# A change to a kernel

A Trainium2 kernel in raw Bass. Each change is traced through the code before it is run; then its result is given, and at the end why.

## The inputs

The reference program's inputs, by name, type and shape:

~~~text
x: float32 [128, 128, 2048]
cond_128: float32 [128, 128]
fside_S_0: float32 [128]
L0_cond_W0: float32 [128, 128]
L0_cond_b0: float32 [128]
L0_cond_W1: float32 [128, 128]
L0_cond_b1: float32 [128]
L0_cond_W2: float32 [128, 8]
L0_cond_b2: float32 [8]
L0_cond_weight: float32 [8, 128, 128, 1]
L0_cond_bias_k: float32 [8, 128]
L1_cond_weight: float32 [128, 32, 9]
L1_cond_c_weight: float32 [128, 128]
L2_cond_W0: float32 [128, 128]
L2_cond_b0: float32 [128]
L2_cond_W1: float32 [128, 128]
L2_cond_b1: float32 [128]
L2_cond_W2: float32 [128, 8]
L2_cond_b2: float32 [8]
L2_cond_weight: float32 [8, 128, 128, 1]
L2_cond_bias_k: float32 [8, 128]
L3_cond_weight: float32 [128, 32, 9]
L3_cond_c_weight: float32 [128, 128]
~~~

## The kernel

This version passes the check below.

~~~python
import concourse.bass as bass
from concourse import mybir
from contextlib import ExitStack
def build_cond_resid(nc, x, small, mix_w, mix_b, conv_w, consts, scratch, out):
    fp32 = mybir.dt.float32
    f32r = mybir.dt.float32r
    ALU = mybir.AluOpType
    ACT = mybir.ActivationFunctionType
    AX_X = mybir.AxisListType.X
    B, C, T = x.shape
    PH = 4
    G = 4
    CG = C // G
    N = T // PH
    OFF = 3
    K = mix_b.shape[0]
    NL = 4
    HALO = N + 2
    SHIFTS = OFF * PH
    HIGH, LOW = 0, 1
    DENSE = range(PH - 1, SHIFTS - PH + 1)
    SPARSE = (((10, 2, 2), (0, 0, 1), (9, 1, 1)),
              ((1, 0, 2), (2, 2, 1), (11, 3, 1)),
              ((2, 0, 2), (9, 2, 2)))
    MIXES, CONVS = (0, 2), (1, 3)
    FIRST = 5 * 128 + 4 + 4 * K
    COLUMN, WIDTH = (0, 1, G + 1, G + 2), (1, G, 1, G)
    ctx = ExitStack()
    with ctx:
        def sb(name, shape, dt=fp32):
            return ctx.enter_context(nc.sbuf_tensor(name, shape, dt))
        def sem(name):
            return ctx.enter_context(nc.semaphore(name))
        x_t = sb("x_t", [128, G, N])
        y1 = sb("y1", [128, 2, PH, HALO], f32r)
        y1_full = sb("y1_full", [128, PH, HALO])
        y2 = sb("y2", [128, 2, G, N], f32r)
        y3 = sb("y3", [128, 2, PH, HALO], f32r)
        y3_full = sb("y3_full", [128, PH, HALO])
        o_ph = sb("o_ph", [128, G, N])
        o_ch = sb("o_ch", [128, PH, N])
        o_t = sb("o_t", [128, T])
        mix_sb = {l: sb(f"mix_sb{l}", [128, C, K + 1]) for l in MIXES}
        prod = {l: sb(f"prod{l}", [128, C, K + 1]) for l in MIXES}
        m_sum = {l: sb(f"m_sum{l}", [128, C]) for l in MIXES}
        m_own = sb("m_own", [128, 2, C], f32r)
        m_parts = sb("m_parts", [128, G, 2, C], f32r)
        bias = [sb(f"bias{l}", [128, WIDTH[l]]) for l in range(NL)]
        conv_raw = {l: sb(f"conv_raw{l}", [128, SHIFTS * 128]) for l in CONVS}
        conv_parts = {l: sb(f"conv_parts{l}", [128, 2, len(DENSE), 128], f32r) for l in CONVS}
        bias_table = sb("bias_table", [128, B, sum(WIDTH)])
        att_table = sb("att_table", [128, B, len(MIXES), K + 1])
        att_first = sb("att_first", [128, len(MIXES), K + 1])
        ps = ctx.enter_context(nc.psum_tensor("ps", [128, 8, N], fp32))
        consts_sb = sb("consts_sb", [128, 160])
        ident = consts_sb[:, 0:128]
        ident_g = consts_sb[:, 128:160]
        def flat(tile, pattern):
            return tile[:].rearrange(f"lane {pattern} -> lane ({pattern})")
        room = sb("room", [128, small.shape[1]])
        taken = [0]
        def part_of(shape):
            width = 1
            for n in shape[1:]:
                width *= n
            first = taken[0]
            taken[0] += width
            view = room[0:shape[0], first:first + width]
            names = "abcd"[:len(shape) - 1]
            return view if len(shape) == 2 else view.rearrange(
                f"p ({' '.join(names)}) -> p {' '.join(names)}", **dict(zip(names, shape[1:])))
        emb_sb = part_of([128, B])
        mlp_w_sb = part_of([128, 4, 128])
        mlp_b_sb = part_of([128, 4])
        w2_sb = part_of([128, 2, K])
        b2_sb = part_of([128, 2, K])
        assert taken[0] == FIRST
        ctx_w_sb = part_of([128, 2, G, 128])
        side_sb = part_of([128, G])
        assert taken[0] == small.shape[1]
        mix_b_sb = sb("mix_b_sb", [K, 2, 128])
        hidden0 = sb("hidden0", [128, 2, B])
        hidden1 = sb("hidden1", [128, 2, B])
        att_sb = sb("att_sb", [128, 2, K])
        att_t = sb("att_t", [K, 2, B])
        logits = sb("logits", [128, 2, K])
        expo = sb("expo", [128, 2, K])
        top, neg_max, total, inv = (sb(n, [128, 2]) for n in ("top", "neg_max", "total", "inv"))
        spare = sb("spare", [128, 1])
        first_in, ctx_in, mix_b_in = sem("first_in"), sem("ctx_in"), sem("mix_b_in")
        mix_in = {l: sem(f"mix_in{l}") for l in MIXES}
        conv_in = {l: sem(f"conv_in{l}") for l in CONVS}
        hid0_mm, ctx_mm, hid1_mm = sem("hid0_mm"), sem("ctx_mm"), sem("hid1_mm")
        logit_mm, att_mm, att_t_mm, mix_b_mm = sem("logit_mm"), sem("att_mm"), sem("att_t_mm"), sem("mix_b_mm")
        hid0_set, hid1_set, expo_set = sem("hid0_set"), sem("hid1_set"), sem("expo_set")
        conv_high_set, mix_b_read = sem("conv_high_set"), sem("mix_b_read")
        table_act, table_dve = sem("table_act"), sem("table_dve")
        dve_chain = sem("dve_chain")
        logits_set, ctx_read, att_set = sem("logits_set"), sem("ctx_read"), sem("att_set")
        att_t_set = sem("att_t_set")
        conv_ident_set, conv_set = sem("conv_ident_set"), sem("conv_set")
        scaled = {l: sem(f"scaled{l}") for l in MIXES}
        summed = {l: sem(f"summed{l}") for l in MIXES}
        own_high, own_set, stored = sem("own_high"), sem("own_set"), sem("stored")
        att_first_mm, att_first_set = sem("att_first_mm"), sem("att_first_set")
        filler_set = sem("filler_set")
        spare_set, ones_set, zeros_set = sem("spare_set"), sem("ones_set"), sem("zeros_set")
        x_in = sem("x_in")
        m_in = sem("m_in")
        shuffled = [sem(f"shuffled{p}") for p in range(PH)]
        out_done = sem("out_done")
        mm = [sem(f"mm{l}") for l in range(NL)]
        full_first = sem("full_first")
        high_set = [sem(f"high_set{l}") for l in range(3)]
        low_set = [sem(f"low_set{l}") for l in range(3)]
        phases_set = sem("phases_set")
        in_time_set = sem("in_time_set")
        regroup_mm = sem("regroup_mm")
        last_set = [sem(f"last_set{q}") for q in range(G)]
        bias_set = [sem(f"bias_set{l}") for l in range(NL)]
        def steps(step):
            for i in range(3):
                step(i, False)
        def last_steps(step):
            for i in range(B - 2, B + 2):
                step(i, False)
        def has(i, inner, lag):
            return inner or 0 <= i - lag < B
        def nth(j, k):
            return 4 * j + k + 1
        def is_last(i):
            return i - 2 == B - 1
        def by_phase(q):
            return ps[:, q, :].rearrange("c (m p) -> c p m", p=PH)
        def last_in_time(q, half):
            rows, part = slice(64 * half, 64 * half + 64), slice(q * N // PH, (q + 1) * N // PH)
            return x_t[rows, q, :].rearrange("c (n p) -> c n p", p=PH), ps[rows, 0:PH, part].rearrange("c p n -> c n p")
        def segment(tile, q):
            return tile[:, :, 1 + q * (N // PH):1 + (q + 1) * (N // PH)]
        def conv_dense(layer):
            return conv_raw[layer][:, DENSE[0] * 128:(DENSE[-1] + 1) * 128]
        block = ctx.enter_context(nc.Block())
        @block.sync
        def _(sp):
            def load_x(j):
                sp.dma_start(flat(x_t, "q n"), x[j]).then_inc(x_in, 16)
            def store_matrix(j):
                sp.wait_ge(own_set, j + 1)
                sp.dma_start(scratch[bass.ds(j, 1)].rearrange("s c w o -> (s c) (w o)"),
                             flat(m_own, "w o").bitcast(fp32)).then_inc(stored, 16)
            def load_matrix(j, first):
                if not first:
                    sp.wait_ge(mm[2], 4 * j)
                sp.wait_ge(stored, 16 * j + 16)
                for q in range(G):
                    sp.dma_start(m_parts[CG * q:CG * (q + 1)].rearrange("c g w o -> c g (w o)").bitcast(fp32),
                                 scratch[bass.ds(j, 1)].rearrange("s (g c) w o -> (s c) g (w o)", g=G)).then_inc(m_in, 16)
            def shuffle(j, g):
                sp.wait_ge(phases_set, nth(j, g))
                for p in range(PH):
                    sp.dma_start(o_ch[CG * g:CG * (g + 1), p, :], o_ph[CG * p:CG * (p + 1), g, :]).then_inc(shuffled[p], 16)
            sp.dma_start(room[:, 0:FIRST], small[:, 0:FIRST]).then_inc(first_in, 16)
            sp.dma_start(consts_sb[:], consts).then_inc(first_in, 16)
            sp.dma_start(mix_b_sb[:], mix_b).then_inc(mix_b_in, 16)
            sp.dma_start(mix_sb[0][:], mix_w[0]).then_inc(mix_in[0], 16)
            load_x(0)
            sp.dma_start(conv_raw[1][:], conv_w[0]).then_inc(conv_in[1], 16)
            sp.dma_start(room[:, FIRST:], small[:, FIRST:]).then_inc(ctx_in, 16)
            sp.dma_start(mix_sb[2][:], mix_w[1]).then_inc(mix_in[2], 16)
            sp.dma_start(conv_raw[3][:], conv_w[1]).then_inc(conv_in[3], 16)
            def step(i, inner):
                moves = has(i, inner, 2) and (inner or not is_last(i))
                if has(i, inner, 0) and has(i, inner, -1):
                    sp.wait_ge(mm[0], 4 * (i + 1))
                    load_x(i + 1)
                if has(i, inner, 3):
                    sp.wait_ge(in_time_set, 4 * (i - 2))
                    sp.dma_start(out[i - 3], o_t[:]).then_inc(out_done, 16)
                if moves:
                    for g in range(G // 2):
                        shuffle(i - 2, g)
                if has(i, inner, 0):
                    store_matrix(i)
                if moves:
                    for g in range(G // 2, G):
                        shuffle(i - 2, g)
                if has(i, inner, 0):
                    load_matrix(i, not inner and i == 0)
                if not inner and is_last(i):
                    for q in range(G):
                        sp.wait_ge(last_set[q], 2)
                        sp.dma_start(out[i - 2][:, q * N:(q + 1) * N], x_t[:, q, :]).then_inc(out_done, 16)
            steps(step)
            with sp.Fori(3, B - 2) as i:
                step(i, True)
            last_steps(step)
            sp.wait_ge(out_done, 16 * (B - 1 + G))
        @block.tensor
        def _(pe):
            def keep_busy(times):
                for _ in range(times):
                    nc.tensor.matmul(ps[:, 7, :], y2[:, HIGH, 0, 0:128], y2[:, HIGH, 0, :], start=True, stop=True)
            def att_to_all(l):
                for k in range(K):
                    last = nc.tensor.matmul(ps[:, 6 - 2 * l + k // 4, k % 4 * B:(k % 4 + 1) * B],
                                            att_sb[:, l, k:k + 1].broadcast_to([128, 128]), ident, start=True, stop=True)
                    if k % 4 == 3:
                        last.then_inc(att_mm, 1)
            pe.wait_ge(filler_set, 1)
            keep_busy(7)
            pe.wait_ge(first_in, 32)
            for l in range(2):
                nc.tensor.matmul(ps[:, l, 0:B], mlp_w_sb[:, 2 * l, :], emb_sb, start=True, stop=True).then_inc(hid0_mm, 1)
            keep_busy(1)
            for l in range(2):
                pe.wait_ge(hid0_set, l + 1)
                nc.tensor.matmul(ps[:, 2 + l, 0:B], mlp_w_sb[:, 2 * l + 1, :], hidden0[:, l, :], start=True, stop=True).then_inc(hid1_mm, 1)
            keep_busy(1)
            for l in range(2):
                pe.wait_ge(hid1_set, l + 1)
                nc.tensor.matmul(ps[:, 4 + l, 0:K], hidden1[:, l, :], w2_sb[:, l, :], start=True, stop=True).then_inc(logit_mm, 1)
            keep_busy(3)
            for l in range(2):
                pe.wait_ge(att_set, l + 1)
                nc.tensor.matmul(ps[:, 2 + l, 0:K], ident[:, 0:1].broadcast_to([128, 128]), att_sb[:, l, :],
                                 start=True, stop=True).then_inc(att_first_mm, 1)
            for l in range(2):
                nc.tensor.matmul(ps[0:K, l, 0:B], att_sb[:, l, :], ident, start=True, stop=True).then_inc(att_t_mm, 1)
            att_to_all(0)
            pe.wait_ge(mix_b_in, 16)
            for l in range(2):
                pe.wait_ge(att_t_set, l + 1)
                pe.wait_ge(att_first_set, l + 1)
                nc.tensor.matmul(ps[:, 2 + l, B:2 * B], mix_b_sb[:, l, :], att_t[:, l, :], start=True, stop=True).then_inc(mix_b_mm, 1)
            def side_bias():
                pe.wait_ge(ctx_in, 16)
                pe.wait_ge(full_first, 2)
                for l in range(2):
                    for g in range(G):
                        last = nc.tensor.matmul(ps[:, l, g * B:(g + 1) * B], ctx_w_sb[:, l, g, :], emb_sb, start=True, stop=True)
                    last.then_inc(ctx_mm, 1)
            PASSES = ((HIGH, HIGH), (HIGH, LOW), (LOW, HIGH))
            def first_mix(i, inner):
                pe.wait_ge(summed[0], i + 1)
                pe.wait_ge(x_in, 16 * (i + 1))
                if not inner and i == 0:
                    pe.wait_ge(mix_b_read, 2)
                if not inner and i == 1:
                    pe.wait_ge(ctx_read, 2)
                for q in range(G):
                    if inner or i >= 2:
                        pe.wait_ge(high_set[2], nth(i - 2, q))
                    nc.tensor.matmul(ps[:, q, :], m_sum[0][:], x_t[:, q, :], start=True, stop=True).then_inc(mm[0], 1)
            def second_mix(i, inner):
                pe.wait_ge(m_in, 16 * G * i)
                for g in range(G):
                    pe.wait_ge(low_set[1], nth(i - 1, g))
                    for n, (m, a) in enumerate(PASSES):
                        first, final = g == 0 and n == 0, g == G - 1 and n == len(PASSES) - 1
                        for p in range(PH):
                            rows = slice(CG * p, CG * (p + 1))
                            if first and has(i, inner, 0):
                                pe.wait_ge(high_set[0], nth(i, p))
                            elif first:
                                pe.wait_ge(high_set[2], nth(i - 2, p))
                            ins = nc.tensor.matmul(ps[:, p, :], m_parts[rows, g, m, :], y2[rows, a, g, :], start=first, stop=final)
                            if final:
                                ins.then_inc(mm[2], 1)
            def sparse(layer, src, begins, wait_bank):
                for r, units in enumerate(SPARSE):
                    for t in range(G):
                        rows = slice(CG * t, CG * (t + 1))
                        if r == 0 and begins:
                            wait_bank(t)
                        for s, p, width in units:
                            q, p_in = divmod(s, PH)
                            final = r == len(SPARSE) - 1 and not begins
                            ins = nc.tensor.matmul(ps[CG * p:CG * (p + width), 4 + t, :],
                                                   conv_raw[layer][rows, 128 * s + CG * p:128 * s + CG * (p + width)],
                                                   src[rows, p_in, q:q + N], start=(r == 0 and begins), stop=final)
                            if final:
                                ins.then_inc(mm[1], 1)
            def dense(layer, src, begins, wait_bank):
                order = sorted(DENSE, key=lambda s: (s % PH, s))
                for k, s in enumerate(order):
                    q, p_in = divmod(s, PH)
                    for n, (w, a) in enumerate(PASSES):
                        first = k == 0 and n == 0 and begins
                        final = k == len(order) - 1 and n == len(PASSES) - 1 and not begins
                        for t in range(G):
                            rows = slice(CG * t, CG * (t + 1))
                            if first:
                                wait_bank(t)
                            ins = nc.tensor.matmul(ps[:, 4 + t, :], conv_parts[layer][rows, w, s - DENSE[0], :],
                                                   src[rows, a, p_in, q:q + N], start=first, stop=final)
                            if final:
                                ins.then_inc(mm[3], 1)
            def step(i, inner):
                now, last, before = has(i, inner, 0), has(i, inner, 1), has(i, inner, 2)
                def free3(t):
                    if last:
                        pe.wait_ge(low_set[1], nth(i - 1, t))
                    else:
                        pe.wait_ge(phases_set, nth(i - 3, t))
                def free1(t):
                    if before:
                        pe.wait_ge(phases_set, nth(i - 2, t))
                    elif last:
                        pe.wait_ge(low_set[1], nth(i - 1, t))
                    elif t % 2 == 0:
                        pe.wait_ge(table_act, 2 - t // 2)
                    else:
                        pe.wait_ge(table_dve, 2 - t // 2)
                if now:
                    first_mix(i, inner)
                if not inner and i == 0:
                    att_to_all(1)
                if before:
                    if not inner and i == 2:
                        pe.wait_ge(conv_set, 2)
                    pe.wait_ge(high_set[2], 4 * (i - 1))
                    sparse(3, y3_full, True, free3)
                    pe.wait_ge(low_set[2], 4 * (i - 1))
                    dense(3, y3, False, free3)
                if last:
                    second_mix(i, inner)
                if now:
                    if not inner and i == 0:
                        pe.wait_ge(zeros_set, 1)
                        pe.wait_ge(conv_set, 1)
                    pe.wait_ge(low_set[0], 4 * (i + 1))
                    dense(1, y1, True, free1)
                    if not inner and i == 0:
                        side_bias()
                        pe.wait_ge(full_first, G)
                    sparse(1, y1_full, False, free1)
            def last_regroup():
                pe.wait_ge(phases_set, 4 * B)
                for p in range(PH):
                    for g in range(G):
                        rows = slice(CG * p, CG * (p + 1))
                        nc.tensor.matmul(ps[CG * g:CG * (g + 1), p, :], consts_sb[rows, CG * p:CG * (p + 1)], o_ph[rows, g, :],
                                         start=True, stop=True).then_inc(regroup_mm, 1)
            steps(step)
            with pe.Fori(3, B - 2) as i:
                step(i, True)
            last_steps(step)
            last_regroup()
        @block.scalar
        def _(act):
            act.wait_ge(spare_set, 1)
            nc.scalar.activation(spare[:], spare[:], ACT.Gelu)
            act.wait_ge(first_in, 32)
            for l in range(2):
                act.wait_ge(hid0_mm, l + 1)
                nc.scalar.activation(hidden0[:, l, :], ps[:, l, 0:B], ACT.Gelu, bias=mlp_b_sb[:, 2 * l:2 * l + 1]).then_inc(hid0_set, 1)
            for l in range(2):
                act.wait_ge(hid1_mm, l + 1)
                nc.scalar.activation(hidden1[:, l, :], ps[:, 2 + l, 0:B], ACT.Gelu,
                                     bias=mlp_b_sb[:, 2 * l + 1:2 * l + 2]).then_inc(hid1_set, 1)
            for l in range(2):
                act.wait_ge(logits_set, l + 1)
                nc.scalar.activation(expo[:, l, :], logits[:, l, :], ACT.Exp, bias=neg_max[:, l:l + 1],
                                     accum_out=total[:, l:l + 1]).then_inc(expo_set, 1)
            def conv_high_part(layer):
                act.wait_ge(conv_ident_set, layer // 2 + 1)
                nc.scalar.copy(flat(conv_parts[layer], "w s m")[:, 0:len(DENSE) * 128], conv_dense(layer)).then_inc(conv_high_set, 1)
            def att_rows(bank, l, half):
                act.wait_ge(att_mm, 2 * l + half + 1)
                nc.scalar.copy(att_table[:, :, l, 4 * half:4 * half + 4].rearrange("c j k -> c k j"),
                               ps[:, bank, :].rearrange("c (k j) -> c k j", k=4)).then_inc(table_act, 1)
            def side_bias():
                for l in range(2):
                    act.wait_ge(ctx_mm, l + 1)
                    for g in range(G):
                        last = nc.scalar.activation(bias_table[:, :, COLUMN[2 * l + 1] + g], ps[:, l, g * B:(g + 1) * B],
                                                    ACT.Identity, bias=side_sb[:, g:g + 1])
                    last.then_inc(ctx_read, 1)
            for l in range(2):
                act.wait_ge(att_t_mm, l + 1)
                nc.scalar.copy(att_t[:, l, :], ps[0:K, l, 0:B]).then_inc(att_t_set, 1)
            att_rows(6, 0, 0)
            for l in range(2):
                act.wait_ge(mix_b_mm, l + 1)
                nc.scalar.copy(bias_table[:, :, COLUMN[2 * l]], ps[:, 2 + l, B:2 * B]).then_inc(mix_b_read, 1)
            def high(layer, j, k, src, dst, full=None):
                act.wait_ge(mm[layer], 8 * j + 2 * (k + 1) if layer == 1 else nth(j, k))
                if k == 0:
                    act.wait_ge(bias_set[layer], j + 1)
                column = bias[layer][:, k % WIDTH[layer]:k % WIDTH[layer] + 1]
                if full is not None:
                    nc.scalar.activation(full, src, ACT.Identity, bias=column)
                nc.scalar.activation(dst, src, ACT.Identity, bias=column).then_inc(high_set[layer], 1)
            def full_of_first():
                for q in range(G):
                    act.wait_ge(low_set[0], q + 1)
                    nc.scalar.activation(segment(y1_full, q), by_phase(q), ACT.Identity, bias=bias[0][:, 0:1]).then_inc(full_first, 1)
            def step(i, inner):
                now, last, before = has(i, inner, 0), has(i, inner, 1), has(i, inner, 2)
                if last:
                    if inner or i > 1:
                        act.wait_ge(mm[2], 4 * (i - 1))
                    for g in range(G):
                        high(1, i - 1, g, ps[:, 4 + g, :], y2[:, HIGH, g, :])
                if not inner and i == 0:
                    for q in range(G):
                        high(0, i, q, by_phase(q), segment(y1[:, HIGH], q))
                        if q == 1:
                            conv_high_part(1)
                    att_rows(4, 1, 0)
                    full_of_first()
                    side_bias()
                    conv_high_part(3)
                elif now:
                    act.wait_ge(mm[1], 8 * i)
                    for q in range(G):
                        high(0, i, q, by_phase(q), segment(y1[:, HIGH], q), segment(y1_full, q))
                if before:
                    final = not inner and is_last(i)
                    for g in range(G // 2 if final else G):
                        act.wait_ge(mm[3], nth(i - 2, g))
                        if g == 0:
                            act.wait_ge(bias_set[3], i - 1)
                            if inner or i > 2:
                                for p in range(PH):
                                    act.wait_ge(shuffled[p], 16 * G * (i - 2))
                        nc.scalar.activation(o_ph[:, g, :], ps[:, 4 + g, :], ACT.Identity,
                                             bias=bias[3][:, g:g + 1]).then_inc(phases_set, 1)
                    if final:
                        act.wait_ge(regroup_mm, G * PH)
                        act.wait_ge(mm[0], 4 * B)
                        for q in range(G):
                            dst, src = last_in_time(q, 0)
                            nc.scalar.copy(dst, src).then_inc(last_set[q], 1)
                if last:
                    if inner or i > 1:
                        act.wait_ge(mm[3], 4 * (i - 1))
                    for p in range(PH):
                        high(2, i - 1, p, ps[:, p, :], y3[:, HIGH, p, 1:N + 1], y3_full[:, p, 1:N + 1])
            steps(step)
            with act.Fori(3, B - 2) as i:
                step(i, True)
            last_steps(step)
        @block.vector
        def _(dve):
            chained = [0]
            def chain(ins):
                chained[0] += 1
                ins.then_inc(dve_chain, 1)
                dve.wait_ge(dve_chain, chained[0])
            def conv_low_part(layer):
                dve.wait_ge(conv_high_set, layer // 2 + 1)
                parts = flat(conv_parts[layer], "w s m")
                half = len(DENSE) * 128
                nc.vector.tensor_tensor(parts[:, half:], conv_dense(layer), parts[:, 0:half].bitcast(fp32),
                                        ALU.subtract).then_inc(conv_set, 1)
            def att_rows(bank, l, half):
                dve.wait_ge(att_mm, 2 * l + half + 1)
                nc.vector.tensor_copy(att_table[:, :, l, 4 * half:4 * half + 4].rearrange("c j k -> c k j"),
                                      ps[:, bank, :].rearrange("c (k j) -> c k j", k=4)).then_inc(table_dve, 1)
            def att_of_first(l):
                dve.wait_ge(att_first_mm, l + 1)
                nc.vector.tensor_copy(att_first[:, l, 0:K], ps[:, 2 + l, 0:K]).then_inc(att_first_set, 1)
            def matrix(layer, j, first=False):
                l = layer // 2
                if first:
                    dve.wait_ge(mix_in[layer], 16)
                    dve.wait_ge(ones_set, 1)
                    dve.wait_ge(att_first_set, l + 1)
                    att = att_first[:, l:l + 1, :]
                else:
                    dve.wait_ge(summed[layer], j)
                    att = att_table[:, bass.ds(j, 1), l, :]
                nc.vector.tensor_tensor(prod[layer][:], mix_sb[layer][:], att.broadcast_to([128, C, K + 1]),
                                        ALU.mult).then_inc(scaled[layer], 1)
                dve.wait_ge(scaled[layer], j + 1)
                if layer == 0 and not first:
                    dve.wait_ge(mm[0], 4 * j)
                nc.vector.tensor_reduce(m_sum[layer][:], prod[layer][:], AX_X, ALU.add).then_inc(summed[layer], 1)
            def halves(j, first=False):
                dve.wait_ge(summed[2], j + 1)
                if not first:
                    dve.wait_ge(stored, 16 * j)
                nc.vector.tensor_copy(m_own[:, HIGH], m_sum[2][:]).then_inc(own_high, 1)
                dve.wait_ge(own_high, j + 1)
                nc.vector.tensor_tensor(m_own[:, LOW], m_sum[2][:], m_own[:, HIGH].bitcast(fp32),
                                        ALU.subtract).then_inc(own_set, 1)
            nc.vector.memset(y2[:, HIGH, 0, :].bitcast(fp32), 0.0).then_inc(filler_set, 1)
            dve.wait_ge(first_in, 32)
            for l in range(2):
                dve.wait_ge(logit_mm, l + 1)
                chain(nc.vector.tensor_tensor(logits[:, l, :], ps[:, 4 + l, 0:K], b2_sb[:, l, :], ALU.add))
                chain(nc.vector.reduce_max(top[:, l:l + 1], logits[:, l, :], AX_X))
                nc.vector.tensor_scalar(neg_max[:, l:l + 1], top[:, l:l + 1], -1.0, None, ALU.mult).then_inc(logits_set, 1)
            for l in range(2):
                dve.wait_ge(expo_set, l + 1)
                chain(nc.vector.reciprocal(inv[:, l:l + 1], total[:, l:l + 1]))
                nc.vector.tensor_scalar(att_sb[:, l, :], expo[:, l, :], inv[:, l:l + 1], None, ALU.mult).then_inc(att_set, 1)
            for l in range(2):
                att_of_first(l)
            matrix(0, 0, first=True)
            att_rows(7, 0, 1)
            def low_from_bank(layer, j, k, dst, src, high):
                dve.wait_ge(high_set[layer], nth(j, k))
                nc.vector.scalar_tensor_tensor(out=dst, in0=src, scalar=bias[layer][:, k % WIDTH[layer]:k % WIDTH[layer] + 1],
                                               in1=high.bitcast(fp32), op0=ALU.add, op1=ALU.subtract).then_inc(low_set[layer], 1)
            def low(layer, j, k, dst, full, high):
                dve.wait_ge(high_set[layer], nth(j, k))
                nc.vector.tensor_tensor(dst, full, high.bitcast(fp32), ALU.subtract).then_inc(low_set[layer], 1)
            def step(i, inner):
                now, last = has(i, inner, 0), has(i, inner, 1)
                if last:
                    for g in range(G):
                        low_from_bank(1, i - 1, g, y2[:, LOW, g, :], ps[:, 4 + g, :], y2[:, HIGH, g, :])
                if not inner and i == 0:
                    for q in range(G):
                        low_from_bank(0, i, q, segment(y1[:, LOW], q), by_phase(q), segment(y1[:, HIGH], q))
                        if q == 1:
                            conv_low_part(1)
                    att_rows(5, 1, 1)
                    matrix(2, 0, first=True)
                    halves(0, first=True)
                    dve.wait_ge(table_act, 2)
                    dve.wait_ge(table_dve, 2)
                    matrix(0, 1)
                elif now:
                    if inner or i + 1 < B:
                        matrix(0, i + 1)
                    for q in range(G):
                        low(0, i, q, segment(y1[:, LOW], q), segment(y1_full, q), segment(y1[:, HIGH], q))
                    matrix(2, i)
                    halves(i)
                if not inner and i == 1:
                    conv_low_part(3)
                if not inner and is_last(i):
                    dve.wait_ge(bias_set[3], B)
                    for p in range(PH):
                        dve.wait_ge(shuffled[p], 16 * G * (B - 1))
                    for g in range(G // 2, G):
                        dve.wait_ge(mm[3], nth(i - 2, g))
                        nc.vector.tensor_scalar(o_ph[:, g, :], ps[:, 4 + g, :], bias[3][:, g:g + 1], None, ALU.add).then_inc(phases_set, 1)
                    dve.wait_ge(regroup_mm, G * PH)
                    dve.wait_ge(mm[0], 4 * B)
                    for q in range(G):
                        dst, src = last_in_time(q, 1)
                        nc.vector.tensor_copy(dst, src).then_inc(last_set[q], 1)
                if last:
                    for p in range(PH):
                        low(2, i - 1, p, y3[:, LOW, p, 1:N + 1], y3_full[:, p, 1:N + 1], y3[:, HIGH, p, 1:N + 1])
            steps(step)
            with dve.Fori(3, B - 2) as i:
                step(i, True)
            last_steps(step)
        @block.gpsimd
        def _(pool):
            nc.gpsimd.memset(spare[:], 0.0).then_inc(spare_set, 1)
            nc.gpsimd.memset(att_first[:, :, K:K + 1], 1.0)
            nc.gpsimd.memset(att_table[:, :, :, K:K + 1], 1.0).then_inc(ones_set, 1)
            for beside in (y1, y3):
                nc.gpsimd.memset(beside[:, :, :, 0:HALO:HALO - 1].bitcast(fp32), 0.0)
            for beside in (y1_full, y3_full):
                last = nc.gpsimd.memset(beside[:, :, 0:HALO:HALO - 1], 0.0)
            last.then_inc(zeros_set, 1)
            def conv_identity(layer):
                pool.wait_ge(conv_in[layer], 16)
                shifts = conv_raw[layer][:].rearrange("p (s m) -> p s m", s=SHIFTS)
                for p in range(PH):
                    own = shifts[:, PH + p, CG * p:CG * (p + 1)]
                    last = nc.gpsimd.tensor_tensor(own, own, ident_g, ALU.add)
                last.then_inc(conv_ident_set, 1)
            def set_bias(layer, j):
                nc.gpsimd.tensor_copy(bias[layer][:], bias_table[:, bass.ds(j, 1), COLUMN[layer]:COLUMN[layer] + WIDTH[layer]].rearrange("c j g -> c (j g)")).then_inc(bias_set[layer], 1)
            def in_time(j):
                ov = o_t[:].rearrange("c (n p) -> c p n", p=PH)
                for p in range(PH):
                    nc.gpsimd.tensor_copy(ov[:, p, :], o_ch[:, p, :]).then_inc(in_time_set, 1)
            def step(i, inner):
                now, last, before = has(i, inner, 0), has(i, inner, 1), has(i, inner, 2)
                if now and last:
                    pool.wait_ge(low_set[1], 4 * i)
                    set_bias(1, i)
                if now and (inner or i + 1 < B):
                    if not inner and i == 0:
                        pool.wait_ge(full_first, G)
                    pool.wait_ge(high_set[0], 4 * (i + 1))
                    set_bias(0, i + 1)
                if before and (inner or i - 1 < B):
                    pool.wait_ge(phases_set, 4 * (i - 1))
                    set_bias(3, i - 1)
                if before and (inner or not is_last(i)):
                    if inner or i > 2:
                        pool.wait_ge(out_done, 16 * (i - 2))
                    for p in range(PH):
                        pool.wait_ge(shuffled[p], 16 * G * (i - 1))
                if last and (inner or i < B):
                    pool.wait_ge(high_set[2], 4 * i)
                    set_bias(2, i)
                if before and (inner or not is_last(i)):
                    in_time(i - 2)
            pool.wait_ge(first_in, 32)
            pool.wait_ge(mix_b_read, 2)
            for layer in MIXES:
                set_bias(layer, 0)
            conv_identity(1)
            conv_identity(3)
            pool.wait_ge(ctx_read, 2)
            for layer in CONVS:
                set_bias(layer, 0)
            steps(step)
            with pool.Fori(3, B - 2) as i:
                step(i, True)
            last_steps(step)
def kernel(x, cond_128, fside_S_0, **weights):
    import numpy as np
    import concourse.bacc as bacc
    from concourse.bass_utils import run_bass_kernel_spmd
    dense, conv = ("L0_cond_", "L2_cond_"), ("L1_cond_", "L3_cond_")
    w = {name: np.asarray(a) for name, a in weights.items()}
    x, cond, side = np.asarray(x), np.asarray(cond_128), np.asarray(fside_S_0)
    B, C, T = x.shape
    K = w["L0_cond_bias_k"].shape[0]
    G, PH, SHIFTS = 4, 4, 12
    CG = C // G
    TAPS = w["L1_cond_weight"].shape[2]
    def by_phases(a):
        a = a.reshape(*a.shape[:-1], G, 1, CG)
        return np.broadcast_to(a, (*a.shape[:-2], PH, CG)).reshape(*a.shape[:-2], PH * CG)
    def by_shifts(taps):
        t = np.zeros((G, CG, SHIFTS, PH, CG), taps.dtype)
        v = taps.reshape(G, CG, CG, TAPS)
        for s in range(SHIFTS):
            for p_out in range(PH):
                if 0 <= s - p_out < TAPS:
                    t[:, :, s, p_out, :] = v[:, :, :, s - p_out].transpose(0, 2, 1)
        return t.reshape(G * CG, SHIFTS * PH * CG)
    consts = np.zeros((128, 160), np.float32)
    consts[:, 0:128] = np.eye(128)
    consts[:, 128:160] = np.arange(128)[:, None] % CG == np.arange(CG)
    def mixing(a):
        return np.concatenate([a[..., 0].transpose(2, 1, 0), np.eye(C, dtype=a.dtype)[:, :, None]], axis=2)
    small = [
        cond.T,
        np.stack([w[p + n] for p in dense for n in ("W0", "W1")], axis=1),
        np.stack([w[p + n] for p in dense for n in ("b0", "b1")], axis=1),
        np.stack([w[p + "W2"] for p in dense], axis=1),
        np.broadcast_to(np.stack([w[p + "b2"] for p in dense]), (128, 2, K)),
        np.stack([by_phases(w[p + "c_weight"].T) for p in conv], axis=1),
        by_phases(side).T,
    ]
    arrays = {
        "x": x,
        "small": np.concatenate([a.reshape(128, -1) for a in small], axis=1),
        "mix_w": np.stack([mixing(w[p + "weight"]) for p in dense]),
        "mix_b": np.stack([w[p + "bias_k"] for p in dense], axis=1),
        "conv_w": np.stack([by_shifts(w[p + "weight"]) for p in conv]),
        "consts": consts,
    }
    arrays = {name: np.ascontiguousarray(a) for name, a in arrays.items()}
    nc = bacc.Bacc("TRN2", target_bir_lowering=False, num_devices=1)
    aps = {name: nc.dram_tensor(name, a.shape, mybir.dt.from_np(a.dtype), kind="ExternalInput").ap()
           for name, a in arrays.items()}
    scratch = nc.dram_tensor("mixed", (B, C, 2, C), mybir.dt.float32, kind="Internal").ap()
    out = nc.dram_tensor("out", (B, C, T), mybir.dt.float32, kind="ExternalOutput").ap()
    build_cond_resid(nc, scratch=scratch, out=out, **aps)
    r = run_bass_kernel_spmd(nc, [arrays], core_ids=[0])
    return r.results[0]["out"]
~~~

## The check

Each version is built for the chip and then run in the instruction-level simulator with its race detector on. The run must end, and the outputs must be finite and agree with the reference within bounds. A version can fail by a data race, a semaphore race, a deadlock, NaN or inf, wrong values, a read of memory that it has not written, or a refusal by the build. The simulator fills memory that was never written with NaN and refuses most reads of bytes that still belong to an earlier tile.

## Change 1, to the kernel above

~~~diff
--- before.py
+++ after.py
@@ -19,9 +19,8 @@
     SHIFTS = OFF * PH
     HIGH, LOW = 0, 1
     DENSE = range(PH - 1, SHIFTS - PH + 1)
-    SPARSE = (((10, 2, 2), (0, 0, 1), (9, 1, 1)),
-              ((1, 0, 2), (2, 2, 1), (11, 3, 1)),
-              ((2, 0, 2), (9, 2, 2)))
+    WIDE = (((1, 0, 2), (10, 2, 2)), ((2, 0, 2), (9, 2, 2)))
+    NARROW = (((0, 0, 1), (9, 1, 1), (2, 2, 1), (11, 3, 1)),)
     MIXES, CONVS = (0, 2), (1, 3)
     FIRST = 5 * 128 + 4 + 4 * K
     COLUMN, WIDTH = (0, 1, G + 1, G + 2), (1, G, 1, G)
@@ -37,6 +36,7 @@
         y2 = sb("y2", [128, 2, G, N], f32r)
         y3 = sb("y3", [128, 2, PH, HALO], f32r)
         y3_full = sb("y3_full", [128, PH, HALO])
+        y2_full = sb("y2_full", [128, N])
         o_ph = sb("o_ph", [128, G, N])
         o_ch = sb("o_ch", [128, PH, N])
         o_t = sb("o_t", [128, T])
@@ -110,7 +110,7 @@
         shuffled = [sem(f"shuffled{p}") for p in range(PH)]
         out_done = sem("out_done")
         mm = [sem(f"mm{l}") for l in range(NL)]
-        full_first = sem("full_first")
+        full_set = [sem(f"full_set{l}") for l in range(3)]
         high_set = [sem(f"high_set{l}") for l in range(3)]
         low_set = [sem(f"low_set{l}") for l in range(3)]
         phases_set = sem("phases_set")
@@ -171,7 +171,7 @@
             def step(i, inner):
                 moves = has(i, inner, 2) and (inner or not is_last(i))
                 if has(i, inner, 0) and has(i, inner, -1):
-                    sp.wait_ge(mm[0], 4 * (i + 1))
+                    sp.wait_ge(mm[0], 8 * (i + 1))
                     load_x(i + 1)
                 if has(i, inner, 3):
                     sp.wait_ge(in_time_set, 4 * (i - 2))
@@ -219,7 +219,7 @@
             for l in range(2):
                 pe.wait_ge(hid1_set, l + 1)
                 nc.tensor.matmul(ps[:, 4 + l, 0:K], hidden1[:, l, :], w2_sb[:, l, :], start=True, stop=True).then_inc(logit_mm, 1)
-            keep_busy(3)
+            keep_busy(5)
             for l in range(2):
                 pe.wait_ge(att_set, l + 1)
                 nc.tensor.matmul(ps[:, 2 + l, 0:K], ident[:, 0:1].broadcast_to([128, 128]), att_sb[:, l, :],
@@ -234,7 +234,7 @@
                 nc.tensor.matmul(ps[:, 2 + l, B:2 * B], mix_b_sb[:, l, :], att_t[:, l, :], start=True, stop=True).then_inc(mix_b_mm, 1)
             def side_bias():
                 pe.wait_ge(ctx_in, 16)
-                pe.wait_ge(full_first, 2)
+                pe.wait_ge(full_set[0], 2)
                 for l in range(2):
                     for g in range(G):
                         last = nc.tensor.matmul(ps[:, l, g * B:(g + 1) * B], ctx_w_sb[:, l, g, :], emb_sb, start=True, stop=True)
@@ -247,10 +247,20 @@
                     pe.wait_ge(mix_b_read, 2)
                 if not inner and i == 1:
                     pe.wait_ge(ctx_read, 2)
-                for q in range(G):
-                    if inner or i >= 2:
-                        pe.wait_ge(high_set[2], nth(i - 2, q))
-                    nc.tensor.matmul(ps[:, q, :], m_sum[0][:], x_t[:, q, :], start=True, stop=True).then_inc(mm[0], 1)
+                if not inner and i < 2:
+                    for q in range(G):
+                        nc.tensor.matmul(ps[:, q, :], m_sum[0][:], x_t[:, q, :], start=True, stop=True).then_inc(mm[0], 2)
+                    return
+                for r in range(G):
+                    for t in range(G):
+                        rows, q = slice(CG * t, CG * (t + 1)), (t + r + 1) % G
+                        if r == 0:
+                            pe.wait_ge(full_set[2], nth(i - 2, q))
+                        for h in range(2):
+                            half = slice(64 * h, 64 * (h + 1))
+                            ins = nc.tensor.matmul(ps[half, q, :], m_sum[0][rows, half], x_t[rows, q, :], start=(r == 0), stop=(r == G - 1))
+                            if r == G - 1:
+                                ins.then_inc(mm[0], 1)
             def second_mix(i, inner):
                 pe.wait_ge(m_in, 16 * G * i)
                 for g in range(G):
@@ -260,21 +270,22 @@
                         for p in range(PH):
                             rows = slice(CG * p, CG * (p + 1))
                             if first and has(i, inner, 0):
-                                pe.wait_ge(high_set[0], nth(i, p))
+                                pe.wait_ge(full_set[0], nth(i, p))
                             elif first:
-                                pe.wait_ge(high_set[2], nth(i - 2, p))
+                                pe.wait_ge(full_set[2], nth(i - 2, p))
                             ins = nc.tensor.matmul(ps[:, p, :], m_parts[rows, g, m, :], y2[rows, a, g, :], start=first, stop=final)
                             if final:
                                 ins.then_inc(mm[2], 1)
             def sparse(layer, src, begins, wait_bank):
-                for r, units in enumerate(SPARSE):
+                lots = WIDE + NARROW if begins else NARROW + WIDE
+                for r, units in enumerate(lots):
                     for t in range(G):
                         rows = slice(CG * t, CG * (t + 1))
                         if r == 0 and begins:
                             wait_bank(t)
                         for s, p, width in units:
                             q, p_in = divmod(s, PH)
-                            final = r == len(SPARSE) - 1 and not begins
+                            final = r == len(lots) - 1 and not begins
                             ins = nc.tensor.matmul(ps[CG * p:CG * (p + width), 4 + t, :],
                                                    conv_raw[layer][rows, 128 * s + CG * p:128 * s + CG * (p + width)],
                                                    src[rows, p_in, q:q + N], start=(r == 0 and begins), stop=final)
@@ -298,13 +309,17 @@
             def step(i, inner):
                 now, last, before = has(i, inner, 0), has(i, inner, 1), has(i, inner, 2)
                 def free3(t):
-                    if last:
+                    if last and t == G - 1:
+                        pe.wait_ge(full_set[1], i)
+                    elif last:
                         pe.wait_ge(low_set[1], nth(i - 1, t))
                     else:
                         pe.wait_ge(phases_set, nth(i - 3, t))
                 def free1(t):
                     if before:
                         pe.wait_ge(phases_set, nth(i - 2, t))
+                    elif last and t == G - 1:
+                        pe.wait_ge(full_set[1], i)
                     elif last:
                         pe.wait_ge(low_set[1], nth(i - 1, t))
                     elif t % 2 == 0:
@@ -318,7 +333,7 @@
                 if before:
                     if not inner and i == 2:
                         pe.wait_ge(conv_set, 2)
-                    pe.wait_ge(high_set[2], 4 * (i - 1))
+                    pe.wait_ge(full_set[2], 4 * (i - 1))
                     sparse(3, y3_full, True, free3)
                     pe.wait_ge(low_set[2], 4 * (i - 1))
                     dense(3, y3, False, free3)
@@ -332,7 +347,7 @@
                     dense(1, y1, True, free1)
                     if not inner and i == 0:
                         side_bias()
-                        pe.wait_ge(full_first, G)
+                        pe.wait_ge(full_set[0], G)
                     sparse(1, y1_full, False, free1)
             def last_regroup():
                 pe.wait_ge(phases_set, 4 * B)
@@ -383,28 +398,31 @@
             for l in range(2):
                 act.wait_ge(mix_b_mm, l + 1)
                 nc.scalar.copy(bias_table[:, :, COLUMN[2 * l]], ps[:, 2 + l, B:2 * B]).then_inc(mix_b_read, 1)
-            def high(layer, j, k, src, dst, full=None):
-                act.wait_ge(mm[layer], 8 * j + 2 * (k + 1) if layer == 1 else nth(j, k))
+            def from_bank(layer, j, k, src, dst, done):
+                act.wait_ge(mm[layer], nth(j, k) if layer == 2 else 8 * j + 2 * (k + 1))
                 if k == 0:
                     act.wait_ge(bias_set[layer], j + 1)
-                column = bias[layer][:, k % WIDTH[layer]:k % WIDTH[layer] + 1]
-                if full is not None:
-                    nc.scalar.activation(full, src, ACT.Identity, bias=column)
-                nc.scalar.activation(dst, src, ACT.Identity, bias=column).then_inc(high_set[layer], 1)
+                nc.scalar.activation(dst, src, ACT.Identity,
+                                     bias=bias[layer][:, k % WIDTH[layer]:k % WIDTH[layer] + 1]).then_inc(done[layer], 1)
+            def high_of_full(layer, count, full, dst):
+                act.wait_ge(full_set[layer], count)
+                nc.scalar.copy(dst, full).then_inc(high_set[layer], 1)
             def full_of_first():
                 for q in range(G):
                     act.wait_ge(low_set[0], q + 1)
-                    nc.scalar.activation(segment(y1_full, q), by_phase(q), ACT.Identity, bias=bias[0][:, 0:1]).then_inc(full_first, 1)
+                    nc.scalar.activation(segment(y1_full, q), by_phase(q), ACT.Identity, bias=bias[0][:, 0:1]).then_inc(full_set[0], 1)
             def step(i, inner):
                 now, last, before = has(i, inner, 0), has(i, inner, 1), has(i, inner, 2)
                 if last:
                     if inner or i > 1:
                         act.wait_ge(mm[2], 4 * (i - 1))
-                    for g in range(G):
-                        high(1, i - 1, g, ps[:, 4 + g, :], y2[:, HIGH, g, :])
+                    for g in range(G - 1):
+                        from_bank(1, i - 1, g, ps[:, 4 + g, :], y2[:, HIGH, g, :], high_set)
+                    from_bank(1, i - 1, G - 1, ps[:, 3 + G, :], y2_full[:], full_set)
+                    high_of_full(1, i, y2_full[:], y2[:, HIGH, G - 1, :])
                 if not inner and i == 0:
                     for q in range(G):
-                        high(0, i, q, by_phase(q), segment(y1[:, HIGH], q))
+                        from_bank(0, i, q, by_phase(q), segment(y1[:, HIGH], q), high_set)
                         if q == 1:
                             conv_high_part(1)
                     att_rows(4, 1, 0)
@@ -414,7 +432,9 @@
                 elif now:
                     act.wait_ge(mm[1], 8 * i)
                     for q in range(G):
-                        high(0, i, q, by_phase(q), segment(y1[:, HIGH], q), segment(y1_full, q))
+                        from_bank(0, i, q, by_phase(q), segment(y1_full, q), full_set)
+                    for q in range(G):
+                        high_of_full(0, nth(i, q), segment(y1_full, q), segment(y1[:, HIGH], q))
                 if before:
                     final = not inner and is_last(i)
                     for g in range(G // 2 if final else G):
@@ -428,7 +448,7 @@
                                              bias=bias[3][:, g:g + 1]).then_inc(phases_set, 1)
                     if final:
                         act.wait_ge(regroup_mm, G * PH)
-                        act.wait_ge(mm[0], 4 * B)
+                        act.wait_ge(mm[0], 8 * B)
                         for q in range(G):
                             dst, src = last_in_time(q, 0)
                             nc.scalar.copy(dst, src).then_inc(last_set[q], 1)
@@ -436,7 +456,9 @@
                     if inner or i > 1:
                         act.wait_ge(mm[3], 4 * (i - 1))
                     for p in range(PH):
-                        high(2, i - 1, p, ps[:, p, :], y3[:, HIGH, p, 1:N + 1], y3_full[:, p, 1:N + 1])
+                        from_bank(2, i - 1, p, ps[:, p, :], y3_full[:, p, 1:N + 1], full_set)
+                    for p in range(PH):
+                        high_of_full(2, nth(i - 1, p), y3_full[:, p, 1:N + 1], y3[:, HIGH, p, 1:N + 1])
             steps(step)
             with act.Fori(3, B - 2) as i:
                 step(i, True)
@@ -475,7 +497,7 @@
                                         ALU.mult).then_inc(scaled[layer], 1)
                 dve.wait_ge(scaled[layer], j + 1)
                 if layer == 0 and not first:
-                    dve.wait_ge(mm[0], 4 * j)
+                    dve.wait_ge(mm[0], 8 * j)
                 nc.vector.tensor_reduce(m_sum[layer][:], prod[layer][:], AX_X, ALU.add).then_inc(summed[layer], 1)
             def halves(j, first=False):
                 dve.wait_ge(summed[2], j + 1)
@@ -510,8 +532,9 @@
             def step(i, inner):
                 now, last = has(i, inner, 0), has(i, inner, 1)
                 if last:
-                    for g in range(G):
+                    for g in range(G - 1):
                         low_from_bank(1, i - 1, g, y2[:, LOW, g, :], ps[:, 4 + g, :], y2[:, HIGH, g, :])
+                    low(1, i - 1, G - 1, y2[:, LOW, G - 1, :], y2_full[:], y2[:, HIGH, G - 1, :])
                 if not inner and i == 0:
                     for q in range(G):
                         low_from_bank(0, i, q, segment(y1[:, LOW], q), by_phase(q), segment(y1[:, HIGH], q))
@@ -540,7 +563,7 @@
                         dve.wait_ge(mm[3], nth(i - 2, g))
                         nc.vector.tensor_scalar(o_ph[:, g, :], ps[:, 4 + g, :], bias[3][:, g:g + 1], None, ALU.add).then_inc(phases_set, 1)
                     dve.wait_ge(regroup_mm, G * PH)
-                    dve.wait_ge(mm[0], 4 * B)
+                    dve.wait_ge(mm[0], 8 * B)
                     for q in range(G):
                         dst, src = last_in_time(q, 1)
                         nc.vector.tensor_copy(dst, src).then_inc(last_set[q], 1)
@@ -580,9 +603,7 @@
                     pool.wait_ge(low_set[1], 4 * i)
                     set_bias(1, i)
                 if now and (inner or i + 1 < B):
-                    if not inner and i == 0:
-                        pool.wait_ge(full_first, G)
-                    pool.wait_ge(high_set[0], 4 * (i + 1))
+                    pool.wait_ge(full_set[0], 4 * (i + 1))
                     set_bias(0, i + 1)
                 if before and (inner or i - 1 < B):
                     pool.wait_ge(phases_set, 4 * (i - 1))
@@ -593,7 +614,7 @@
                     for p in range(PH):
                         pool.wait_ge(shuffled[p], 16 * G * (i - 1))
                 if last and (inner or i < B):
-                    pool.wait_ge(high_set[2], 4 * i)
+                    pool.wait_ge(full_set[2], 4 * i)
                     set_bias(2, i)
                 if before and (inner or not is_last(i)):
                     in_time(i - 2)
~~~

### Trace

1. The diff, hunk by hunk.
 - `SPARSE` becomes `WIDE` (two lots) and `NARROW` (one lot of four units).
 - `y2_full`, a new [128, N] fp32 buffer. Semaphore `full_first` becomes the list `full_set[0..2]`.
 - `load_x`, `matrix` and the two tail copies now count `mm[0]` by 8 per sample.
 - `keep_busy(3)` becomes 5 (bank 7). `side_bias` waits on `full_set[0]`.
 - `first_mix` for i >= 2 becomes 32-row by 64-column matmuls over banks 0..3; for i < 2 it increments by 2.
 - `second_mix`, `free3`, `free1` and the sparse(3) entry wait on `full_set`.
 - ACT: `high` splits into `from_bank` and `high_of_full`. Group 3 of layer 1 goes through `y2_full`.
 - DVE: `low` for group 3 of layer 1. Pool: bias waits move to `full_set`.

2. Sparse units. The old set of (s, p, width) is (10,2,2), (0,0,1), (9,1,1), (1,0,2), (2,2,1), (11,3,1), (2,0,2), (9,2,2). `WIDE + NARROW` holds the same eight. Does the starting lot cover all quadrants? For layer 3 lot 0 is (1,0,2) on partitions 0-63 and (10,2,2) on 64-127, so each quadrant gets one `start=True` and neither clears the other; the Trainium skill gives the zero region as bank by quadrants written. Layer 1 runs `NARROW + WIDE`, and its last lot has two units for each t, hence 8 increments of `mm[1]` per sample in bank order. That agrees with `8 * j + 2 * (k + 1)`. Bank 4+t is still fed only by row group t.

3. Arithmetic of `first_mix` at i = 2. `q = (t + r + 1) % G`: r=0 visits banks 1,2,3,0; r=1 visits 2,3,0,1; r=2 visits 3,0,1,2; r=3 visits 0,1,2,3. Each bank gets each t once, so the 128-row contraction is complete. The r=0 visit is first in program order and is the only one with `start`. The halves write partitions 0-63 and 64-127. Operands are `m_sum[0][rows, half]` [32,64] and `x_t[rows, q, :]` [32,512], fp32, starting at the same partition 32t; output is [64,512] in one bank. Shapes of this kind already run in `sparse`.

4. Counts of `mm[0]`. Samples 0 and 1 add 2 on four matmuls, 8 each. Later samples add 1 on eight matmuls at r=3, in bank order 0..3. `from_bank(0, j, k)` waits for 8j + 2(k+1): for j=2, k=0 that is 18, both halves of bank 0. `load_x` waits 8(i+1), `matrix(0, j)` 8j, the tails 8B. All users are converted. Is an increment of 2 on a matmul legal? The skill's short list says compute semaphores step by 1, while a DMA steps by 16 on the same call; no printed line rejects 2. This stays a residual doubt.

5. Row tiles sharing a bank. Bank 2 is written by t=1 at r=0 and by t=0 at r=1, three slots later. The Trainium skill warns that writes from different row tiles into one bank at once collide. The t=0 visit at r=1 queues behind t=0's own visits at r=0, and t=1 began just after those, so a short overlap on the chip cannot be excluded by a printed line. MATMULs start and complete in program order, so accumulation order holds. Whether the simulator's detector flags two writes of one engine is not shown. This is the riskiest place.

6. Freeing banks 0..3. Old bank readers in layer 2 were two ACT activations; now one, writing `y3_full` and incrementing `full_set[2]`. At i=2 `first_mix` waits nth(0,q) = 2,3,4,1 during r=0, so all four are free before r=1 touches any. `second_mix` at i=1 waits `full_set[0]` 5..8; ACT reaches those after four from `full_of_first`. DVE reads `y1_full`, not banks, for i >= 1. At i = B the branch waits `full_set[2]` nth(B-2,p), whose increments come from ACT's step B-1. Closed.

7. `y2_full`. ACT writes it after `mm[1]` reaches 8j+8, then `act.wait_ge(full_set[layer], count)` with count i orders its own read: sample 0 gives 1, sample 5 gives 6. DVE's `low` waits `high_set[1]` nth(j,3): three from `from_bank` and one from `high_of_full` make 4 per sample. Can sample j+1 overwrite before DVE has read? ACT first waits `mm[2]` at 4(i-1), and PE issued that matmul only after `low_set[1]` nth for group 3. That chain closes it.

8. Bank 7. Only ACT reads it for layer 1 now, so `full_set[1], i` in `free3` covers sample i-1, and `free1` at i=1 waits 1. For groups 0..2 DVE still reads the banks and the `low_set[1]` waits remain. From i=2, `free1` uses `phases_set` as before.

9. `y1_full` and `y3_full` reuse. ACT rewrites `y1_full` after `mm[1]` 8i; PE's `dense(1)` waited `low_set[0]` for the earlier sample, hence DVE and the ACT copy had finished. `y3_full` is rewritten after `mm[3]` 4(i-1), behind `low_set[2]` in PE. `sparse(3)` waits `full_set[2]` 4(i-1), exactly samples 0..i-2; `dense(3)` waits `low_set[2]`, which implies HIGH was written.

10. Removed waits in Pool. `bias[0]` at i=0 lost the `high_set[0]` wait, but `full_of_first` waits `low_set[0]`, which follows `high_set[0]`, so DVE and ACT readers have ended at count 4. Later `high_of_full` reads no bias. `bias[2]` is read only by `from_bank`, counted by `full_set[2]` 4i. `bias[1]` keeps `low_set[1]`, whose in-order DVE increments cover groups 0..2 and, through `high_set`, ACT.

11. Cycles and leftovers. ACT now signals full values before its copies, so PE and Pool are released earlier than before; no new wait points backwards. No use of `full_first`, `SPARSE` or `high(` remains. Space grows by 2 KiB to about 172 KiB with N=512, B=128, K=8. The extra `keep_busy` matmuls write bank 7 before `att_to_all(0)` on the same queue.

12. Weighing. Counts, coverage and buffer reuse all close by lines. What remains is the rotation of row tiles through one bank and the increment by 2, neither of which a printed line shows refused. The riskiest new access is `ps[half, q, :]` from several row tiles; its accumulation is held by in-order MATMULs on one queue and by `start=(r == 0)`. The forecast is a pass, with a bank conflict as the main alternative.

Verdict before the run: it passes the check (chance of passing: 77 in 100).

### Result

The version failed with a data race.

~~~text
PsumBankConflict: PSUM bank conflict (core 0): PE WRITE(ps) and the earlier PE WRITE(ps) both use PSUM bank 2, partitions 0-31, and nothing orders them: the earlier instruction is PE instruction #317 and engine PE is only synchronized with PE instructions through #210. PSUM collision: two Tensor Engine matmuls from different row tiles (stationary operands at SBUF partitions 32 and 0, tiling mode 32x64) write the same PSUM bank quadrant (partitions 0-63 and 0-63) without ordering. The PE array runs different row tiles of one tiling mode concurrently; on trn2 this is NRT error 1004 (PSUM_COLLISION) at 4 or more fp32 columns per matmul and silently wrong sums at 1-2 columns.
Prior Instruction I-645 :  PE Matmult wait:S[full_set2]>=3 out=[dt.float32@ps_set+1024:[[4096, 64], [1, 512]]] in=[dt.float32@x_t_set+66560:[[2048, 32], [1, 512]], dt.float32@m_sum0_set+4096:[[128, 32], [1, 64]]] start_tensor_calc=True stop_tensor_calc=False tile_size=(32, 64) tile_position=(32, 0) 
Current Instruction I-653 :  PE Matmult out=[dt.float32@ps_set+1024:[[4096, 64], [1, 512]]] in=[dt.float32@x_t_set+1024:[[2048, 32], [1, 512]], dt.float32@m_sum0_set:[[128, 32], [1, 64]]] start_tensor_calc=False stop_tensor_calc=False tile_size=(32, 64) tile_position=(0, 0) 
~~~

## Why change 1 failed

Another version passed the same check. Against the failing version (the hunks that bear on the fault; 5 others are left out):

~~~diff
--- before.py
+++ after.py
@@ -247,20 +247,10 @@
                     pe.wait_ge(mix_b_read, 2)
                 if not inner and i == 1:
                     pe.wait_ge(ctx_read, 2)
-                if not inner and i < 2:
-                    for q in range(G):
-                        nc.tensor.matmul(ps[:, q, :], m_sum[0][:], x_t[:, q, :], start=True, stop=True).then_inc(mm[0], 2)
-                    return
-                for r in range(G):
-                    for t in range(G):
-                        rows, q = slice(CG * t, CG * (t + 1)), (t + r + 1) % G
-                        if r == 0:
-                            pe.wait_ge(full_set[2], nth(i - 2, q))
-                        for h in range(2):
-                            half = slice(64 * h, 64 * (h + 1))
-                            ins = nc.tensor.matmul(ps[half, q, :], m_sum[0][rows, half], x_t[rows, q, :], start=(r == 0), stop=(r == G - 1))
-                            if r == G - 1:
-                                ins.then_inc(mm[0], 1)
+                for q in range(G):
+                    if inner or i >= 2:
+                        pe.wait_ge(full_set[2], nth(i - 2, q))
+                    nc.tensor.matmul(ps[:, q, :], m_sum[0][:], x_t[:, q, :], start=True, stop=True).then_inc(mm[0], 1)
             def second_mix(i, inner):
                 pe.wait_ge(m_in, 16 * G * i)
                 for g in range(G):
~~~

In the new `first_mix`, for samples from 2 on, `rows, q = slice(CG * t, CG * (t + 1)), (t + r + 1) % G` sends each 32-row tile to a rotating bank. At r=0, t=1 writes bank 2; at r=1, t=0 writes bank 2. The message names this pair: I-645 at `tile_position=(32, 0)` and I-653 at `tile_position=(0, 0)`, both to partitions 0-63, the later one with no wait.

The only wait in the nest stands under `if r == 0`, so from r=1 on nothing orders one row tile's write after another's. Program order does not help: the message says the array runs different row tiles of one tiling mode concurrently, and the PSUM page leaves that synchronisation to software.

In the repair, the loop `for q in range(G)` issues one full 128-row matmul per bank, with `start=True, stop=True`. No bank then gets row-tile partial sums within `first_mix`, so the fault is removed, not silenced. The counts of `mm[0]` return to 4 per sample to match.

A chip would be harmed: for two row tiles in one bank and quadrant, message and PSUM page both give error 1004 at 4 or more fp32 columns; these matmuls have 512.

The trace in hindsight. Step 5 found the exact pair, bank 2 with t=1 at r=0 and t=0 at r=1, and quoted the rule, then left it as a residual doubt. It leaned on "MATMULs start and complete in program order", and step 12 closed the verdict on that. That order does not keep two row tiles from writing one bank at the same time, and the PSUM page reports error 1004 at 4 or more fp32 columns and silently wrong sums at 1-2 when they do, so "accumulation order holds" was not safe either. Step 12's "neither of which a printed line shows refused" is false for the rotation: the PSUM page says different row tiles cannot access one bank at the same time and leaves the ordering to software.

"Three slots later" is right in (r, t) slots. Each slot issues two matmuls, so the first-half write of t=1 at r=0 and that of t=0 at r=1 are six matmuls apart. No distance counts as ordering here anyway.

The printed code showed it: `sparse` and `dense` tie each row group t to its own bank `4 + t`, `second_mix` ties p to bank p, while the new line rotates q with r. Step 3's remark that such shapes already run in `sparse` missed this difference.

To carry over. When a full-height matmul is split into row tiles of one tiling mode, check that each PSUM bank and quadrant is written by one row tile only, or that a semaphore wait or an explicit drain separates the tiles; TensorE program order does not count.
